# A change to a kernel

A Trainium2 kernel in raw Bass. Each change is traced through the code before it is run; then its result is given, and at the end why.

## The inputs

From the reference program:

~~~python
kernel_name = 'mk_adaln_attn_ffn_d1_seqx_r8_5ad9c4'
~~~

The reference program's inputs, by name, type and shape:

~~~text
x: float32 [128, 32, 256]
cond_2048: float32 [128, 256]
L0_cond_rms_weight: float32 [256]
L0_cond_Wk: float32 [256, 256]
L0_cond_Wo: float32 [256, 256]
L0_cond_ln_gamma: float32 [256]
L0_cond_ln_beta: float32 [256]
L0_attn_W_attn: float32 [256, 768]
L0_attn_b_attn: float32 [768]
L0_attn_W_proj: float32 [256, 256]
L0_attn_b_proj: float32 [256]
L0_cond2_W_ih: float32 [256, 768]
L0_cond2_W_hh: float32 [256, 768]
L0_cond2_b_ih: float32 [768]
L0_cond2_b_hh: float32 [768]
L0_ffn_weight: float32 [256, 256]
L0_ffn_scale_weight: float32 [256]
L0_ffn_bias: float32 [256]
~~~

## The kernel

This version passes the check below. Parts that the changes do not touch are left out, as marked.

~~~python
from contextlib import ExitStack
import numpy as np
import concourse.bass as bass
from concourse import mybir
ALU = mybir.AluOpType
ACT = mybir.ActivationFunctionType
AX_X = mybir.AxisListType.X
F32 = mybir.dt.float32
I32 = mybir.dt.int32
F32R = mybir.dt.float32r
B, S, E = 128, 32, 256
NH, HD = 32, 8
NBLK = 8
P = 128
C = E // P
TB = P // S
GT = 4
GB = GT * TB
NG = B // GB
NT = B // TB
HG = 4
RH = 2
KH = P // RH // 8
NQ = NH // HG
HW = NQ // 2
GC = GT * P
GH = 2
TH = GT // GH
# ... lines 29 to 32 left out
SCALE = float(np.float32(1.0) / np.sqrt(np.float32(HD)))
QUADS = S // 4
CHAINS = ((0,), (1,), (2, 3, 4), (5, 6, 7))
CW = max(len(c) for c in CHAINS)
EARLY = 6
DMA = 16
# ... lines 39 to 41 left out
V_GAMMA, V_BETA, V_BPROJ, V_FFNB, V_BIH, V_BHH, V_BQ, V_BK, V_BV = 0, 2, 4, 6, 8, 14, 20, 22, 24
NVEC = 26
R_Q, R_RMS, R_FSC = range(3)
NROW = 3
def shape_constants():
# ... lines 47 to 53 left out
    share = np.zeros((P, GC), np.float32)
# ... lines 55 to 58 left out
    head_key = np.where(np.arange(P)[:, None] // S == np.arange(HG), key, 0.0)
# ... lines 60 to 63 left out
K_HEAD_KEY = K_SHARE + GC
NCONST = K_HEAD_KEY + HG
def adaln_attn_gru_ffn(nc, x_tok, x_feat, cond_t, wkwo, wqkv, wp, wih, whh, wf, vecs, rows, consts, v_dram, out):
    ctx = ExitStack()
    with ctx:
        def sb(name, shape, dt=F32):
            return ctx.enter_context(nc.sbuf_tensor(name, shape, dt))
        def sem(name):
            return ctx.enter_context(nc.semaphore(name))
        xf = sb("xf", [P, C, NG, S, GB])
        yT_r = [sb(f"yT_r{k}", [P, C, GC], F32R) for k in range(2)]
        mx = sb("mx", [P, 2, NH])
        rden = sb("rden", [P, NH])
        on = sb("on", [P, E])
# ... lines 78 to 82 left out
        ssq = sb("ssq", [P, NG])
        dotq = sb("dotq", [P, NG])
        rinv = sb("rinv", [P, NG])
        cs = sb("cs", [P, NG])
# ... lines 87 to 89 left out
        wcol = sb("wcol", [P, NG])
        ra = sb("ra", [P, MH])
        share_r = sb("share_r", [P, GC], F32R)
# ... lines 93 to 105 left out
        w_ih = sb("w_ih", [P, C, 3 * E])
        w_hh = sb("w_hh", [P, C, 3 * E])
        vec = sb("vec", [P, NVEC])
# ... lines 109 to 114 stand in the diff
        w_qkv_r = [sb(f"w_qkv_r{k}", [P, C, 3 * E], F32R) for k in range(2)]
        with ExitStack() as first_group_only:
            w_qkv = first_group_only.enter_context(nc.sbuf_tensor("w_qkv", [P, C, 3 * E], F32))
            kw_ahead = first_group_only.enter_context(nc.sbuf_tensor("kw_ahead", [P, NG + 1, E], F32))
            blkT_odd = first_group_only.enter_context(nc.sbuf_tensor("blkT_odd", [P, C, GB, NBLK], F32))
        w_ih_r = [sb(f"w_ih_r{k}", [P, C, 3 * E], F32R) for k in range(2)]
        w_f_r = [sb(f"w_f_r{k}", [P, C, E], F32R) for k in range(2)]
        with ExitStack() as attention_only:
            kbd = attention_only.enter_context(nc.sbuf_tensor("kbd", [P, C, KH, GC], F32))
            vbd = attention_only.enter_context(nc.sbuf_tensor("vbd", [P, HG + 1, GH, TB, TH * VW], F32))
            qn = attention_only.enter_context(nc.sbuf_tensor("qn", [P, 2, C, GC], F32))
            kn = attention_only.enter_context(nc.sbuf_tensor("kn", [P, C, GC], F32))
            vn = attention_only.enter_context(nc.sbuf_tensor("vn", [P, GH, HG, TH * VW], F32))
            sc = attention_only.enter_context(nc.sbuf_tensor("sc", [P, 2, NH * S], F32))
# ... lines 129 to 135 stand in the diff
        zc = sb("zc", [P, C, B])
        zh = sb("zh", [P, C, B])
        npre = sb("npre", [P, C, B])
# ... lines 139 to 142 left out
        Q_COLS, K_COLS, V_COLS = (slice(m * E, (m + 1) * E) for m in range(3))
# ... lines 144 to 147 left out
        share = kst[:, K_SHARE:K_SHARE + GC]
        head_key = kst[:, K_HEAD_KEY:K_HEAD_KEY + HG]
        ps_s = ctx.enter_context(nc.psum_tensor("ps_s", [P, 1024], F32))
        ps_t = ctx.enter_context(nc.psum_tensor("ps_t", [P, 1024], F32))
        ps_o = ctx.enter_context(nc.psum_tensor("ps_o", [P, 512], F32))
        ps_m = ctx.enter_context(nc.psum_tensor("ps_m", [P, 512], F32))
        ps_a = ctx.enter_context(nc.psum_tensor("ps_a", [P, 1024], F32))
        l_xf = [sem(f"l_xf{k}") for k in range(NG)]
# ... lines 156 to 158 left out
        l_qkv = sem("l_qkv")
        l_wp = sem("l_wp")
# ... lines 161 to 193 left out
        eps_added = sem("eps_added")
        std_done = sem("std_done")
        mean_neg = sem("mean_neg")
# ... lines 197 to 208 stand in the diff
        k_mm = sem("k_mm")
        v_mm = sem("v_mm")
        q_out = sem("q_out")
        k_out = sem("k_out")
# ... lines 213 to 229 left out
        w_ready = sem("w_ready")
# ... lines 231 to 249 left out
        f_mm = sem("f_mm")
        f_out = sem("f_out")
        stored = [[sem(f"stored{q}_{m}") for m in range(C)] for q in range(2)]
# ... lines 253 to 259 stand in the diff
        def product_bank(k):
            return {0: ps_a[:, 0:512], 1: ps_m[:, :], 2: ps_t[:, 0:512], 3: ps_t[:, 512:1024],
                    4: ps_s[:, 512:1024], 5: ps_m[:, :]}.get(k, ps_a[:, 0:512])
# ... lines 263 to 270 left out
        def gate_bank(which, m):
            return {"r": ps_s, "z": ps_t, "n": ps_a}[which][:, m * 512:(m + 1) * 512]
# ... lines 273 to 287 left out
        def _(sp):
            def load_x(k):
                sp.dma_start(xf[:, :, k, :, :].rearrange("p c t b -> p c (t b)"), x_feat[k]).then_inc(l_xf[k], DMA)
            load_x(0)
            sp.dma_start(w_kwo[:, :, :], wkwo).then_inc(l_kwo, DMA)
            sp.dma_start(row[:, :, :], rows).then_inc(l_small, DMA)
            sp.dma_start(vec[:, :], vecs).then_inc(l_small, DMA)
            sp.dma_start(kst[:, :], consts).then_inc(l_small, DMA)
            load_x(1)
            load_x(2)
            sp.dma_start(xg[:, :, :], x_group(0)).then_inc(l_xg, DMA)
            load_x(3)
            sp.dma_start(w_qkv[:, :, :], wqkv).then_inc(l_qkv, DMA)
            sp.dma_start(w_p[:, :, :], wp).then_inc(l_wp, DMA)
            for k in range(4, NG):
                load_x(k)
            for dst, src in ((w_ih, wih), (w_hh, whh), (w_f, wf)):
                sp.dma_start(dst[:, :, :], src).then_inc(l_gru, DMA)
            sp.dma_start(hT[:, 1, :, :], cond_t).then_inc(l_gru, DMA)
            def load_k(k, half):
                cols = slice(half * TH * P, (half + 1) * TH * P)
                for h in range(KH):
                    sp.dma_start(kbd[h:P:KH, :, h, cols], kn[h:P:KH, :, cols]).then_inc(k_in[half], DMA)
            def save_v(k, half):
                sp.dma_start(v_dram[bass.ds(k, 1), half, :, :, :].rearrange("o h p n -> p (o h) n"),
                             vn[:, half, :, :]).then_inc(v_saved, DMA)
            def load_v(k, half):
                for h in range(HG):
                    sp.dma_start(vbd[32 * h:32 * h + 32, h, half, :, :],
                                 v_dram[bass.ds(k, 1), half, h, :, :].rearrange("o (b s) n -> s (o b) n", b=TB)
                                 ).then_inc(v_in[half], DMA)
            sp.wait_ge(z_done, 2)
            sp.dma_start(xg[:, :, :], x_group(1)).then_inc(l_xg, DMA)
            sp.wait_ge(zeroed, 1)
            sp.wait_ge(k_out, C)
# ... lines 323 to 328 left out
            sp.wait_ge(v_saved, 2 * DMA)
            load_v(0, 0)
            load_v(0, 1)
            def group_loads(g, norm_ahead):
                if norm_ahead:
                    sp.wait_ge(z_done, 2 * g + 4)
                    sp.dma_start(xg[:, :, :], x_group(g + 2)).then_inc(l_xg, DMA)
                sp.wait_ge(k_out, 2 * g + 4)
# ... lines 337 to 342 left out
                sp.wait_ge(v_saved, 2 * DMA * g + 3 * DMA)
# ... lines 344 to 348 left out
                sp.wait_ge(v_saved, 2 * DMA * g + 4 * DMA)
                load_v(g + 1, 1)
            for g in range(NG - 1):
                group_loads(g, g + 2 < NG)
            def store(f, m):
                sp.wait_ge(f_out, 4 * C * f + 4 * m + 4)
                sp.dma_start(out[f, :, m, :], ost[:, f % 2, m, :]).then_inc(stored[f % 2][m], DMA)
            def store_last(half):
                f = QUADS - 1
                cols = slice(2 * half * B, (2 * half + 2) * B)
                sp.wait_ge(f_out, 4 * C * f + 4 * half + 4)
                sp.dma_start(out[f, :, :, cols], ost[:, f % 2, :, cols]).then_inc(stored[f % 2][half], DMA)
# ... lines 361 to 365 left out
            for q in range(2):
                for m in range(C):
                    sp.wait_ge(stored[q][m], DMA * (QUADS // 2))
        @block.gpsimd
        def _(pool):
# ... lines 371 to 377 left out
            def inverse_std(k):
                pool.wait_ge(bn_done, 2 * k + 4)
                pool.wait_ge(y_done, GT * k)
                nc.gpsimd.tensor_tensor(rstd[:, :], mv[:, :, 1], eps_t[:, :], ALU.add).then_inc(eps_added, 1)
                nc.gpsimd.tensor_tensor(centre[:, :], mv[:, :, 0], minus_one[:, :], ALU.mult).then_inc(mean_neg, 1)
# ... lines 383 to 386 left out
                nc.gpsimd.tensor_tensor(centre[:, :], centre[:, :], rstd[:, :], ALU.mult).then_inc(centre_done, 1)
# ... lines 388 to 391 left out
                                        ALU.pow).then_inc(std_done, 1)
            def inverse_rms(j):
                cols = slice(CHAINS[j][0], CHAINS[j][-1] + 1)
# ... lines 395 to 406 stand in the diff
                    pool.wait_ge(kw_mm, k - 1)
                for c in range(C):
                    if k > 1:
                        pool.wait_ge(blk_sum, C * (k - 1) + c + 1)
                    four = xf[:, c, k, :, :].rearrange("p (n a w) b -> p n a w b", a=2, w=2)
                    nc.gpsimd.tensor_tensor(blk_pair[:, c, :, :, :], four[:, :, :, 0, :], four[:, :, :, 1, :],
                                            ALU.add).then_inc(blk_half, 1)
                for c in range(C):
                    pool.wait_ge(blk_half, C * (k - 1) + c + 1)
                    nc.gpsimd.tensor_tensor(blkT(k)[:, c, :, :].rearrange("p b n -> p n b"), blk_pair[:, c, :, 0, :],
                                            blk_pair[:, c, :, 1, :], ALU.add).then_inc(blk_sum, 1)
            def fill_ones():
                ones = vbd[:, HG, :, :, :].rearrange("p f b (n d) -> p (f b n) d", d=HD)
                pool.wait_ge(vbd_zero, 1)
                pool.wait_ge(l_small, 3 * DMA)
                nc.gpsimd.tensor_copy(ones[:, :, 0:HG], head_key.unsqueeze(1).to_broadcast([P, GT * TB * NQ, HG])
# ... lines 423 to 435 left out
            def softmax_shift(n):
                _, kept, shifted, m = halves(n % 2)[1]
                pool.wait_ge(sc_max, 2 * n + 2)
                nc.gpsimd.tensor_tensor(shifted, kept, m.unsqueeze(2).to_broadcast([P, NH // 2, S]),
                                        ALU.subtract).then_inc(sc_sub[1], 1)
            def rest_of_gru_weights(i):
# ... lines 442 to 444 left out
                nc.gpsimd.tensor_tensor(w_r[1], w, w_r[0], ALU.subtract).then_inc(w_lo, 1)
            softmax_shift(0)
            for g in range(NG):
                for i in range(GT):
# ... lines 449 to 456 stand in the diff
                        block_sums(g + EARLY)
                    if i == 2 and g + 2 < NG:
                        inverse_std(g + 2)
                    if g == NG - 2 and i > 0:
                        rest_of_gru_weights(i - 1)
        @block.scalar
        def _(act):
            def copy_out(dst, src):
                return nc.scalar.activation(dst, src, ACT.Copy)
            def cond_out(k):
# ... lines 467 to 469 left out
                copy_out(keys_and_outs(k), product_bank(k).rearrange("p (a e) -> p a e", a=2)).then_inc(kw_out, 1)
            def round_proj(k, bank, first=False):
# ... lines 472 to 476 left out
                copy_out(proj_r[0:MH, :], bank).then_inc(proj_hi, 1)
# ... lines 478 to 481 left out
            def normalise_tokens(k, tiles=range(GT)):
                act.wait_ge(std_done, k + 2 if k else tiles[0] // TH + 1)
                act.wait_ge(centre_done, k + 2 if k else tiles[0] // TH + 1)
# ... lines 485 to 497 stand in the diff
                    act.wait_ge(sc_mm, 2 * GT * (k - 1))
                nc.scalar.activation(qn[:, k % 2, m, :], ps_a[:, m * GC:(m + 1) * GC], ACT.Identity,
                                     bias=bq[:, m:m + 1], scale=SCALE).then_inc(q_out, 1)
            def k_chunk(k, m):
                act.wait_ge(k_mm, C * k + m + 1)
                if m == 0 and k >= 1:
# ... lines 504 to 510 stand in the diff
                    act.wait_ge(v_saved, 2 * DMA * k)
                nc.scalar.activation(vn[:, half, :, :].rearrange("p h (t w) -> p t h w", t=TH),
                                     ps_a[:, half * 512:(half + 1) * 512].rearrange("p (t h w) -> p t h w", t=TH, h=HG),
                                     ACT.Identity, scale=key_factor).then_inc(v_out, 1)
            def softmax_exp(n, p):
                for h in range(2):
                    act.wait_ge(sc_sub[h], n + 1)
                    part = sc[:, p, h * 512:(h + 1) * 512]
                    nc.scalar.activation(part, part, ACT.Exp).then_inc(sc_exp, 1)
            def probs_out(n):
                for h in range(2):
                    act.wait_ge(pt_mm, 2 * n + h + 1)
                    act.wait_ge(pv_mm, n)
                    copy_out(pT[:, h * HW:(h + 1) * HW, :].rearrange("p q n -> p (q n)"),
                             ps_t[:, h * 512:(h + 1) * 512]).then_inc(pt_out, 1)
            def attn_out(n):
# ... lines 527 to 533 stand in the diff
            cond_out(0)
            act.wait_ge(l_small, 3 * DMA)
            copy_out(share_r[:, :], share).then_inc(share_ready, 1)
            copy_out(masked[:, :].rearrange("p (h k) -> p h k", k=S),
# ... lines 538 to 540 left out
            act.wait_ge(l_qkv, DMA)
            round_weights(K_COLS)
            round_weights(Q_COLS)
            cond_out(1)
            normalise_tokens(0, (0, 1))
# ... lines 546 to 555 stand in the diff
            round_proj(1, proj_ps_1)
            act.wait_ge(w_ready, 1)
            q_chunk(0, 0)
            q_chunk(0, 1)
# ... lines 560 to 562 left out
            cond_out(5)
            softmax_exp(0, 0)
            def tile_step(g, i):
# ... lines 566 to 578 stand in the diff
                if i == 0 and g in (0, 2):
                    cond_exp(2 + g // 2)
                if i == 0 and not last_group:
                    k_chunk(g + 1, 1)
                if i == 1 and not last_group:
                    q_chunk(g + 1, 0)
                    q_chunk(g + 1, 1)
                if i == 1 and g + 2 < NG:
                    round_proj(g + 2, proj_ps)
                if i == 2 and not last_group:
                    v_half(g + 1, 0)
                    v_half(g + 1, 1)
                if i == 3 and g + 2 < NG:
                    normalise_tokens(g + 2)
                if i == 3 and g + EARLY < NG:
                    cond_out(g + EARLY)
                if n + 1 < NT:
# ... lines 596 to 602 stand in the diff
                        copy_out(w_ih_r[0][:, i, :], w_ih[:, i, :]).then_inc(w_hi, 1)
                    else:
                        copy_out(w_f_r[0][:, :, :], w_f[:, :, :]).then_inc(w_hi, 1)
            for g in range(NG):
                for i in range(GT):
                    tile_step(g, i)
            nc.scalar.activation(table_probe[:, :], vec[:, 0:1], ACT.Sigmoid)
            attn_out(NT - 1)
            def sigmoid(t, gate):
                dst, mm, done, b0 = {"r": (rg, g_r, s_r, 0), "z": (zg, g_z, s_z, 2)}[gate]
                act.wait_ge(mm, t + 1)
                for c in range(C):
                    nc.scalar.activation(dst[:, c, :], gate_part(gate, c, t), ACT.Sigmoid,
                                         bias=brz[:, b0 + c:b0 + c + 1]).then_inc(done, 1)
# ... lines 617 to 620 left out
            def round_state(t):
# ... lines 622 to 625 left out
                copy_out(h_r[0][:, f % 2, :, slot * B:(slot + 1) * B], hT[:, t % 2, :, :]).then_inc(h_hi, 1)
            def round_input(u):
                for c in range(C):
                    copy_out(x_pair(x_r[0], c, u).rearrange("p (t g b) -> p t g b", t=2, g=NG), step_pair(c, u)
# ... lines 630 to 633 left out
            act.wait_ge(w_ready, 3)
# ... lines 635 to 644 left out
        def _(dve):
            dve.wait_ge(l_xf[0], DMA)
            for c in range(C):
                nc.vector.tensor_reduce(blkT(0)[:, c, :, :].rearrange("p b n -> p n b"),
                                        xf[:, c, 0, :, :].rearrange("p (n w) b -> p n b w", w=S // NBLK),
# ... lines 650 to 656 stand in the diff
                nc.vector.tensor_tensor_reduce(out=junk[:, 0, :], in0=keys, in1=keys, scale=1.0, scalar=0.0,
                                               op0=ALU.mult, op1=ALU.add, accum_out=ssq[:, col]).then_inc(kw_red, 1)
                nc.vector.tensor_tensor_reduce(out=junk[:, 1, :], in0=keys, in1=wqr[:, :], scale=1.0, scalar=0.0,
                                               op0=ALU.mult, op1=ALU.add, accum_out=dotq[:, col]).then_inc(kw_red, 1)
            def cond_mean(j):
                cols = slice(CHAINS[j][0], CHAINS[j][-1] + 1)
                dve.wait_ge(kw_red, 2 * CHAINS[j][-1] + 2)
                nc.vector.tensor_scalar(rinv[:, cols], ssq[:, cols], 1.0 / E, EPS, ALU.mult, ALU.add).then_inc(c_mean, 1)
            def cond_scores(j):
                cols = slice(CHAINS[j][0], CHAINS[j][-1] + 1)
                dve.wait_ge(c_pow, j + 1)
                nc.vector.tensor_tensor(cs[:, cols], dotq[:, cols], rinv[:, cols], ALU.mult).then_inc(c_dot, 1)
# ... lines 669 to 672 left out
            def cond_shift(j):
                w, row_ps, cTv, top, _ = chain_rows(j)
                dve.wait_ge(c_row, j + 1)
                nc.vector.tensor_reduce(top, row_ps, axis=AX_X, op=ALU.max).then_inc(c_max, 1)
                dve.wait_ge(c_max, j + 1)
                nc.vector.tensor_tensor(cTv, row_ps, top.unsqueeze(2).to_broadcast([w, GB, NBLK]),
                                        ALU.subtract).then_inc(c_sub, 1)
            def cond_normalise(j):
                w, _, cTv, _, total = chain_rows(j)
                dve.wait_ge(c_exp, j + 1)
                nc.vector.tensor_reduce(total, cTv, axis=AX_X, op=ALU.add).then_inc(c_sum, 1)
# ... lines 684 to 686 left out
                nc.vector.tensor_tensor(cTv, cTv, total.unsqueeze(2).to_broadcast([w, GB, NBLK]),
                                        ALU.mult).then_inc(c_wt, 1)
# ... lines 689 to 692 left out
            def select_blocks(k):
# ... lines 694 to 699 left out
                nc.vector.tensor_scalar(ra[:, :], member, weights, None, ALU.mult).then_inc(ra_ready, 1)
            def rest_of_proj(k, bank):
                dve.wait_ge(proj_hi, k + 1)
                nc.vector.tensor_tensor(proj_r[LO_ROW:MH, :], bank[LO_ROW:MH, :], proj_r[LO_ROW:MH, :],
                                        ALU.subtract).then_inc(proj_lo, 1)
            def add_proj_half(k, h, banks):
                if h == 0:
                    dve.wait_ge(l_xg, DMA * (k + 1))
                    dve.wait_ge(yt_mm, C * k)
                dve.wait_ge(r_mm, 2 * k + h + 1)
                nc.vector.tensor_tensor(y[:, 2 * h:2 * h + 2, :].rearrange("p t e -> p (t e)"),
                                        xg[:, 2 * h:2 * h + 2, :].rearrange("p t e -> p (t e)"),
                                        banks[:, h * 512:(h + 1) * 512], ALU.add).then_inc(z_done, 1)
# ... lines 713 to 715 left out
            def token_stats_half(h):
# ... lines 717 to 726 left out
                part = slice(h * TH, (h + 1) * TH)
                dve.wait_ge(bn_done, 2 * h + 2)
                nc.vector.tensor_scalar(rstd[:, part], mv[:, part, 1], EPS, None, ALU.add).then_inc(eps_added, 1)
            def centre_half(h):
                part = slice(h * TH, (h + 1) * TH)
                dve.wait_ge(std_done, h + 1)
                nc.vector.scalar_tensor_tensor(centre[:, part], mv[:, part, 0], -1.0, rstd[:, part],
                                               ALU.mult, ALU.mult).then_inc(centre_done, 1)
# ... lines 735 to 739 left out
            def mean_and_variance(k):
                dve.wait_ge(bn_done, 2 * k + 3)
                nc.vector.memset(carrier[:, 2:3], 0.0)
                for i in range(GT):
# ... lines 744 to 758 stand in the diff
                        dve.wait_ge(sc_sub[h], n)
                    dve.wait_ge(sc_mm, 2 * n + h + 1)
                    nc.vector.memset(carrier[:, h:h + 1], 0.0)
                    nc.vector.copy_predicated(kept, keep.unsqueeze(1).to_broadcast([P, NH // 2, S]),
                                              ps_s[:, h * 512:(h + 1) * 512].rearrange("p (h k) -> p h k", k=S)
# ... lines 764 to 768 left out
            def softmax_shift(n, p):
                _, kept, shifted, m = halves(p)[0]
                dve.wait_ge(sc_max, 2 * n + 1)
                nc.vector.tensor_tensor(shifted, kept, m.unsqueeze(2).to_broadcast([P, NH // 2, S]),
                                        ALU.subtract).then_inc(sc_sub[0], 1)
            def normalise(n):
                dve.wait_ge(pv_mm, n + 1)
                o5 = ps_o[:, 0:NQ * 40].rearrange("p (q s d) -> p q s d", q=NQ, s=HG + 1)
                nc.vector.reciprocal(rden[:, :].rearrange("p (q s) -> p q s", s=HG),
                                     o5[:, :, HG, 0:HG]).then_inc(den_inv, 1)
                dve.wait_ge(den_inv, n + 1)
                nc.vector.tensor_tensor(
                    on[:, :].rearrange("p (q s d) -> p q s d", q=NQ, s=HG), o5[:, :, 0:HG, :],
                    rden[:, :].rearrange("p (q s) -> p q s", s=HG).unsqueeze(3).to_broadcast([P, NQ, HG, HD]),
                    ALU.mult).then_inc(o_norm, 1)
            def residual(n, g, i):
                dve.wait_ge(x1_mm, n + 1)
                for c in range(C):
                    xs = xf[:, c, bass.ds(g, 1), :, i * TB:(i + 1) * TB].rearrange("p o t b -> p (o b) t")
                    nc.vector.scalar_tensor_tensor(
                        xs, ps_m[:, E + c * P:E + (c + 1) * P].rearrange("p (b t) -> p b t", b=TB),
                        b_out[:, c:c + 1], xs, ALU.add, ALU.add).then_inc(x1_out, 1)
# ... lines 791 to 793 left out
            cond_scores(0)
            cond_shift(0)
# ... lines 796 to 798 left out
            add_proj_half(0, 0, ps_a)
            token_stats_half(0)
            add_proj_half(0, 1, ps_a)
            centre_half(0)
            token_stats_half(1)
# ... lines 804 to 823 stand in the diff
            select_blocks(1)
            rest_of_weights(3, V_COLS)
            rest_of_proj(1, proj_ps_1)
            cond_sums(4)
            cond_mean(2)
            add_proj(1, ps_t)
            token_stats(1)
            mean_and_variance(1)
            cond_scores(2)
# ... lines 833 to 836 left out
            def gru_constants():
                dve.wait_ge(l_gru, 4 * DMA)
                nc.vector.tensor_tensor(w_f[:, :, :], w_f[:, :, :], row[:, R_FSC, :].unsqueeze(1).to_broadcast([P, C, E]),
                                        ALU.mult).then_inc(w_ready, 1)
                nc.vector.tensor_tensor(brz[:, :], vec[:, V_BIH:V_BIH + 4], vec[:, V_BHH:V_BHH + 4],
                                        ALU.add).then_inc(w_ready, 1)
            def tile_step(g, i):
                n = GT * g + i
                norm_ahead = g + 2 < NG
                if n > 0:
                    normalise(n - 1)
                if i == 0 and g + 5 < NG:
                    cond_sums(g + 5)
                if i == 0 and g == 2:
                    cond_mean(3)
                if i == 1 and g in (0, 2):
# ... lines 853 to 858 stand in the diff
                    cond_scores(3)
                if i == 1 and g in (0, 2):
                    keep_weights(2 + g // 2)
# ... lines 862 to 868 left out
                if i == 0 and g in (0, 2):
                    cond_shift(2 + g // 2)
# ... lines 871 to 878 left out
            for g in range(NG):
# ... lines 880 to 882 left out
            residual(NT - 1, NG - 1, GT - 1)
            def state(t):
# ... lines 885 to 888 left out
                for c in range(C):
                    dve.wait_ge(s_r, C * t + c + 1)
                    nc.vector.scalar_tensor_tensor(rg[:, c, :], ps_o[:, c * B:(c + 1) * B],
                                                   vec[:, V_BHH + 4 + c:V_BHH + 5 + c], rg[:, c, :],
                                                   ALU.add, ALU.mult).then_inc(rh_done, 1)
                for c in range(C):
                    dve.wait_ge(rh_done, C * t + c + 1)
                    nc.vector.scalar_tensor_tensor(npre[:, c, :], gate_part("n", c, t),
                                                   vec[:, V_BIH + 4 + c:V_BIH + 5 + c], rg[:, c, :],
                                                   ALU.add, ALU.add).then_inc(npre_done, 1)
                dve.wait_ge(s_z, C * t + C)
                nc.vector.tensor_scalar(zc[:, :, :], zg[:, :, :], -1.0, 1.0, ALU.mult, ALU.add).then_inc(zc_done, 1)
                nc.vector.tensor_tensor(zh[:, :, :], zg[:, :, :], old, ALU.mult).then_inc(zh_done, 1)
                dve.wait_ge(zc_done, t + 1)
                for c in range(C):
                    dve.wait_ge(n_done, C * t + c + 1)
                    nc.vector.tensor_tensor(ng[:, c, :], ng[:, c, :], zc[:, c, :], ALU.mult).then_inc(nz_done, 1)
                dve.wait_ge(zh_done, t + 1)
                for c in range(C):
                    dve.wait_ge(nz_done, C * t + c + 1)
                    nc.vector.tensor_tensor(new[:, c, :], ng[:, c, :], zh[:, c, :], ALU.add).then_inc(h_done, 1)
            def rest_of_state(t):
                f, part = t // 4, slice(t % 4 * B, (t % 4 + 1) * B)
                dve.wait_ge(h_hi, t + 1)
                nc.vector.tensor_tensor(h_r[1][:, f % 2, :, part], hT[:, t % 2, :, :], h_r[0][:, f % 2, :, part],
                                        ALU.subtract).then_inc(h_lo, 1)
            def rest_of_input(u):
                for c in range(C):
                    dve.wait_ge(x_hi, C * u + c + 1)
                    lo, hi = (x_pair(x, c, u).rearrange("p (t g b) -> p t g b", t=2, g=NG)
                              for x in (x_r[1], x_r[0]))
                    nc.vector.tensor_tensor(lo, step_pair(c, u), hi, ALU.subtract).then_inc(x_lo, 1)
            def emit_step(f, m, e, src):
                nc.vector.scalar_tensor_tensor(
# ... lines 923 to 925 left out
                    ALU.add, ALU.add).then_inc(f_out, 1)
            def emit(f, m):
                if f >= 2:
                    dve.wait_ge(stored[f % 2][m], DMA * (f // 2))
# ... lines 930 to 932 left out
            def emit_last(half, bank):
                f = QUADS - 1
                dve.wait_ge(f_mm, C * f + half + 1)
                if half == 0:
                    for m in range(C):
                        dve.wait_ge(stored[f % 2][m], DMA * (f // 2))
# ... lines 939 to 957 left out
        def _(pe):
# ... lines 959 to 988 left out
            def transpose_y(k):
                pe.wait_ge(z_done, 2 * k + 2)
                if 2 <= k < NG - EARLY + 2:
                    pe.wait_ge(kw_out, k + EARLY - 1)
                for c in range(C):
                    for i in range(GT):
                        pe.wait_ge(y_done, GT * k + i + 1)
                        last = nc.tensor.transpose(ps_a[:, c * 512 + i * P:c * 512 + (i + 1) * P],
                                                   y[:, i, c * P:(c + 1) * P], ident)
                    last.then_inc(yt_mm, 1)
            def transpose_first_y():
                pe.wait_ge(z_done, 2)
                for i in range(GT):
                    pe.wait_ge(y_done, i + 1)
                    for c in range(C):
                        last = nc.tensor.transpose(ps_a[:, c * 512 + i * P:c * 512 + (i + 1) * P],
                                                   y[:, i, c * P:(c + 1) * P], ident)
                        if i == GT - 1:
# ... lines 1007 to 1017 stand in the diff
                                                        w_qkv_r[a][:, c, E + m * P:E + (m + 1) * P], yT_r[b][:, c, :],
                                                        start=(a == b == c == 0), stop=(b == 1 and c == C - 1))
                        if lo:
                            last.then_inc(k_mm, 1)
            def project_qk(k, first_col, done, m):
                bank = ps_a[:, m * GC:(m + 1) * GC]
                for a, b in ((0, 0), (1, 0), (0, 1)):
                    if b == 1:
                        pe.wait_ge(yt_lo, C * k + C)
                    for c in range(C):
                        last = nc.tensor.matmul(bank, w_qkv_r[a][:, c, first_col + m * P:first_col + (m + 1) * P],
                                                yT_r[b][:, c, :], start=(a == b == c == 0), stop=(b == 1 and c == C - 1))
                last.then_inc(done, 1)
            def project_v(k, h):
                for i in (2 * h, 2 * h + 1):
                    for c in range(C):
                        for a, b in ((0, 0), (1, 0), (0, 1)):
                            last = nc.tensor.matmul(ps_a[:, i * E:(i + 1) * E], yT_r[a][:, c, i * P:(i + 1) * P],
# ... lines 1036 to 1051 stand in the diff
                    project_qk(k, 0, q_mm, h)
                elif i == 2:
                    pe.wait_ge(q_out, 2 * k + h + 1)
                    if 0 < k < NG - 1:
                        pe.wait_ge(z_done, 2 * k + 2 + h + 1)
                    project_v(k, h)
            def scores(n, g, i, first=False):
                pe.wait_ge(k_in[i // 2], KH * DMA * (g + 1))
# ... lines 1060 to 1062 left out
                for c in range(C):
                    for r in range(RH):
                        rows = slice(r * P // RH, (r + 1) * P // RH)
                        for b in range(TB):
                            cols = slice(i * P + b * S, i * P + (b + 1) * S)
                            out_cols = slice((r * C + c) * KH * S, (r * C + c + 1) * KH * S)
                            last = nc.tensor.matmul(ps_s[b * S:(b + 1) * S, out_cols], qn[rows, g % 2, c, cols],
                                                    kbd[rows, c, :, cols], start=True, stop=True,
# ... lines 1071 to 1082 left out
            def probs_v(n, g, i):
                pe.wait_ge(v_in[i // 2], HG * DMA * (g + 1))
                pe.wait_ge(pt_out, 2 * n + 2)
                for q in range(NQ):
# ... lines 1087 to 1093 left out
            def transpose_attn(n):
                pe.wait_ge(o_norm, n + 1)
                for c in range(C):
                    last = nc.tensor.transpose(ps_m[:, c * P:(c + 1) * P], on[:, c * P:(c + 1) * P], ident)
# ... lines 1098 to 1111 left out
            pe.wait_ge(l_kwo, DMA)
            block_products(0)
            keep_warm(4)
            pe.wait_ge(l_small, 3 * DMA)
# ... lines 1116 to 1118 left out
            pe.wait_ge(kw_out, 1)
            batch_proj(0, proj_ps)
            block_product(1, 0)
# ... lines 1122 to 1145 stand in the diff
            scores(0, 0, 0, first=True)
            block_products(5)
            def from_state(t, gates, first=False):
                old = hT[:, (t + 1) % 2, :, :]
                for which in gates:
                    done = {"r": g_r, None: g_n, "z": g_z}[which]
                    col = {"r": 0, "z": E, None: 2 * E}[which]
                    for c in range(C):
                        for m in range(C):
                            dst = gate_part(which, m, t) if which else ps_o[:, m * B:(m + 1) * B]
                            last = nc.tensor.matmul(dst, w_hh[:, c, col + m * P:col + (m + 1) * P], old[:, c, :],
# ... lines 1157 to 1159 left out
                    if not first:
                        last.then_inc(done, 1)
            def tile_step(g, i):
                n = GT * g + i
                last_group, norm_ahead = g + 1 == NG, g + 2 < NG
                if i == 0 and not last_group:
# ... lines 1166 to 1172 left out
                if norm_ahead and i == 2:
                    pe.wait_ge(q_out, 2 * g + 4)
                    spread_proj(g + 2, ps_a)
# ... lines 1176 to 1182 left out
                if i < 3 and not last_group:
                    work_ahead(g + 1, i, 0)
                    work_ahead(g + 1, i, 1)
                if g + EARLY < NG and i == 3:
# ... lines 1187 to 1194 left out
                if n == NT - 1:
                    pe.wait_ge(l_gru, 4 * DMA)
                    pe.wait_ge(sc_out, 2 * NT)
                    from_state(0, ("r",), first=True)
            for g in range(NG):
# ... lines 1200 to 1237 left out
            def ffn_last(half, bank):
                f = QUADS - 1
                cols = slice(2 * half * B, (2 * half + 2) * B)
                pe.wait_ge(h_lo, 4 * f + 2 * half + 2)
                for m in range(C):
                    last = exact_product(bank[:, 2 * m * B:(2 * m + 2) * B], w_f_r, m * P,
                                         [h[:, f % 2, :, cols] for h in h_r], first=(m == 0))
# ... lines 1245 to 1286 left out
def kernel(x, cond_2048, L0_cond_rms_weight, L0_cond_Wk, L0_cond_Wo, L0_cond_ln_gamma, L0_cond_ln_beta,
           L0_attn_W_attn, L0_attn_b_attn, L0_attn_W_proj, L0_attn_b_proj, L0_cond2_W_ih, L0_cond2_W_hh,
# ... lines 1289 to 1293 left out
    wa, ba = a["L0_attn_W_attn"], a["L0_attn_b_attn"]
    def chunks(w):
        return w.reshape(C, P, -1).transpose(1, 0, 2)
    def qk_cols(w):
        return w.reshape(-1, RH, C, KH, HD).transpose(0, 2, 1, 4, 3).reshape(-1, E)
    def v_cols(w):
        return w.reshape(-1, NQ, HG, HD).transpose(0, 2, 1, 3).reshape(-1, E)
    def feature(v):
        return v.reshape(-1, P).T
    vecs = np.concatenate([feature(a[n]) for n in (
        "L0_cond_ln_gamma", "L0_cond_ln_beta", "L0_attn_b_proj", "L0_ffn_bias", "L0_cond2_b_ih", "L0_cond2_b_hh")]
        + [feature(qk_cols(ba[0:E])[0]), feature(qk_cols(ba[E:2 * E])[0]), feature(ba[2 * E:])], 1)
    rows = np.stack([cond[1], a["L0_cond_rms_weight"], a["L0_ffn_scale_weight"]])
    ins = {
        "x_tok": x.reshape(B * S // P, P, E),
        "x_feat": x.reshape(NG, GB, S, C, P).transpose(0, 4, 3, 2, 1).reshape(NG, P, C, S * GB),
        "cond_t": chunks(cond.T),
        "wkwo": np.concatenate([chunks(a["L0_cond_Wk"].T), chunks(a["L0_cond_Wo"].T)], 2),
        "wqkv": np.concatenate([chunks(qk_cols(wa[:, 0:E])), chunks(qk_cols(wa[:, E:2 * E])),
                                chunks(v_cols(wa[:, 2 * E:]))], 2),
        "wp": chunks(a["L0_attn_W_proj"]),
        "wih": chunks(a["L0_cond2_W_ih"]),
        "whh": chunks(a["L0_cond2_W_hh"]),
        "wf": chunks(a["L0_ffn_weight"].T),
        "vecs": vecs,
        "rows": np.broadcast_to(rows[None], (P, NROW, E)),
        "consts": shape_constants(),
# ... lines 1321 to 1328 left out
    v_dram = nc.dram_tensor("v_dram", (NG, GH, HG, P, TH * VW), F32, kind="Internal").ap()
    adaln_attn_gru_ffn(nc, *args, v_dram, out)
    r = run_bass_kernel_spmd(nc, [arrays], core_ids=[0])
    got = r.results[0]["out_feat"]
    return got.reshape(QUADS, P, C, 4, B).transpose(4, 0, 3, 2, 1).reshape(B, S, E)
~~~

## The check

Each version is built for the chip and then run in the instruction-level simulator with its race detector on. The run must end, and the outputs must be finite and agree with the reference within bounds. A version can fail by a data race, a semaphore race, a deadlock, NaN or inf, wrong values, a read of memory that it has not written, or a refusal by the build. The simulator fills memory that was never written with NaN and refuses most reads of bytes that still belong to an earlier tile. The race detector takes semaphore waits and drains, with what follows from them, as order. Queue order serves between TensorE's matmuls and transposes, except in the row-tile case below; on another engine it does not order a compute instruction's write after an earlier compute instruction's read, whatever the distance. It also counts as data races, when nothing orders them, two engines on one PSUM bank and 32-partition quadrant, reads included; two matmuls from different row tiles of one tiling mode into one bank and quadrant; and two Pool instructions in which different Q7 cores both read or both write the same 16 partitions, the cores being counted from each operand's start partition. A wait on an engine's compute instruction covers its earlier compute instructions. Most reads of SBUF or PSUM bytes last written under another tensor's name are refused, padding included.

## Change 1, to the kernel above

~~~diff
--- before.py
+++ after.py
@@ -109,6 +109,7 @@
         brz = sb("brz", [P, 4])
         row = sb("row", [P, NROW, E])
         bq = sb("bq", [P, C])
+        b_qkv = sb("b_qkv", [P, 3 * C])
         b_out = sb("b_out", [P, C])
         kst = sb("kst", [P, NCONST])
         hT = sb("hT", [P, 2, C, B])
@@ -129,7 +130,6 @@
             pT = attention_only.enter_context(nc.sbuf_tensor("pT", [P, NQ, P], F32))
             xg = attention_only.enter_context(nc.sbuf_tensor("xg", [P, GT, E], F32))
             y = attention_only.enter_context(nc.sbuf_tensor("y", [P, GT, E], F32))
-            yT = attention_only.enter_context(nc.sbuf_tensor("yT", [P, C, GC], F32))
             masked = attention_only.enter_context(nc.sbuf_tensor("masked", [P, NH * S], F32))
         rg = sb("rg", [P, C, B])
         zg = sb("zg", [P, C, B])
@@ -197,12 +197,13 @@
         centre_done = sem("centre_done")
         y_done = sem("y_done")
         yt_mm = sem("yt_mm")
-        yt_out = sem("yt_out")
         yt_hi = sem("yt_hi")
         yt_lo = sem("yt_lo")
         wqkv_hi = sem("wqkv_hi")
         wqkv_lo = sem("wqkv_lo")
         v_saved = sem("v_saved")
+        beta_mm = sem("beta_mm")
+        b_qkv_done = sem("b_qkv_done")
         bv_mm = sem("bv_mm")
         b_out_done = sem("b_out_done")
         q_mm = sem("q_mm")
@@ -253,7 +254,8 @@
         block = ctx.enter_context(nc.Block())
         proj_ps = ps_a[0:MH, 0:E]
         proj_ps_1 = ps_s[0:MH, 0:E]
-        bias_ps = ps_s[:, 0:C]
+        shift_ps = ps_s[:, 0:3 * C]
+        bias_ps = ps_s[:, 3 * C:4 * C]
         warm_ps = ps_s[:, 512:768]
         def blkT(k):
             return (blkT_even, blkT_odd)[k % 2]
@@ -395,12 +397,6 @@
                 pool.wait_ge(c_mean, j + 1)
                 nc.gpsimd.tensor_tensor(rinv[:, cols], rinv[:, cols], minus_half[:, 0:len(CHAINS[j])],
                                         ALU.pow).then_inc(c_pow, 1)
-            def rest_of_y(k):
-                for c in range(C):
-                    pool.wait_ge(yt_hi, C * k + c + 1)
-                    pool.wait_ge(yt_out, C * k + c + 1)
-                    nc.gpsimd.tensor_tensor(yT_r[1][:, c, :], yT[:, c, :], yT_r[0][:, c, :],
-                                            ALU.subtract).then_inc(yt_lo, 1)
             def block_sums(k):
                 pool.wait_ge(l_xf[k], DMA)
                 if k > 1:
@@ -449,8 +445,6 @@
                     n = GT * g + i
                     if i == 0 and g == 2:
                         inverse_rms(3)
-                    if i == 0 and g + 1 < NG:
-                        rest_of_y(g + 1)
                     if n + 1 < NT:
                         softmax_shift(n + 1)
                     if i == 1 and g + EARLY < NG:
@@ -485,13 +479,9 @@
                 for i in tiles:
                     nc.scalar.activation(y[:, i, :], y[:, i, :], ACT.Identity, bias=centre[:, i:i + 1],
                                          scale=rstd[:, i:i + 1]).then_inc(y_done, 1)
-            def transpose_out(k, c, dst, out_sem):
+            def round_y(k, c):
                 act.wait_ge(yt_mm, C * k + c + 1)
-                if k == 0 and c == 1:
-                    act.wait_ge(yt_out, 1)
-                nc.scalar.activation(dst[:, c, :], ps_a[:, c * 512:(c + 1) * 512], ACT.Identity,
-                                     bias=vec[:, V_BETA + c:V_BETA + c + 1],
-                                     scale=vec[:, V_GAMMA + c:V_GAMMA + c + 1]).then_inc(out_sem, 1)
+                copy_out(yT_r[0][:, c, :], ps_a[:, c * 512:(c + 1) * 512]).then_inc(yt_hi, 1)
             def q_chunk(k, m):
                 act.wait_ge(q_mm, C * k + m + 1)
                 if m == 0 and k >= 2:
@@ -504,7 +494,7 @@
                     for half in range(GH):
                         act.wait_ge(k_in[half], KH * DMA * k)
                 nc.scalar.activation(kn[:, m, :], ps_a[:, m * GC:(m + 1) * GC], ACT.Identity,
-                                     bias=vec[:, V_BK + m:V_BK + m + 1], scale=1.0).then_inc(k_out, 1)
+                                     bias=b_qkv[:, C + m:C + m + 1], scale=1.0).then_inc(k_out, 1)
             def v_half(k, half):
                 act.wait_ge(v_mm, 2 * k + half + 1)
                 if half == 0:
@@ -527,7 +517,9 @@
                 act.wait_ge(ot_mm, n + 1)
                 copy_out(oT[:, :, :].rearrange("p c n -> p (c n)"), ps_m[:, 0:E]).then_inc(ot_out, 1)
             def round_weights(cols):
-                copy_out(w_qkv_r[0][:, :, cols], w_qkv[:, :, cols]).then_inc(wqkv_hi, 1)
+                for c in range(C):
+                    nc.scalar.activation(w_qkv_r[0][:, c, cols], w_qkv[:, c, cols], ACT.Identity,
+                                         scale=vec[:, V_GAMMA + c:V_GAMMA + c + 1]).then_inc(wqkv_hi, 1)
             act.wait_ge(warm_zeros, 1)
             copy_out(vbd[:, :, :, :, :].rearrange("p f h b n -> p (f h b) n"),
                      oT[:, 0, :].unsqueeze(1).to_broadcast([P, (HG + 1) * GH * TB, TH * VW])).then_inc(vbd_zero, 1)
@@ -546,10 +538,11 @@
             round_weights(V_COLS)
             normalise_tokens(0, (2, 3))
             cond_out(2)
-            transpose_out(0, 0, yT_r[0], yt_hi)
-            transpose_out(0, 1, yT_r[0], yt_hi)
+            round_y(0, 0)
+            round_y(0, 1)
             cond_out(3)
             cond_exp(1)
+            act.wait_ge(b_qkv_done, 1)
             k_chunk(0, 0)
             k_chunk(0, 1)
             cond_out(4)
@@ -566,13 +559,10 @@
                 n = GT * g + i
                 last_group = g + 1 == NG
                 if i == 0 and not last_group:
-                    transpose_out(g + 1, 0, yT_r[0], yt_hi)
-                    transpose_out(g + 1, 0, yT, yt_out)
-                    transpose_out(g + 1, 1, yT_r[0], yt_hi)
+                    round_y(g + 1, 0)
+                    round_y(g + 1, 1)
                 if n > 0:
                     attn_out(n - 1)
-                if i == 0 and not last_group:
-                    transpose_out(g + 1, 1, yT, yt_out)
                 probs_out(n)
                 if i == 0 and not last_group:
                     k_chunk(g + 1, 0)
@@ -596,7 +586,7 @@
                     softmax_exp(n + 1, (n + 1) % 2)
                 if g == NG - 2 and i <= C:
                     if i == 0:
-                        act.wait_ge(wqkv_lo, 3)
+                        act.wait_ge(wqkv_lo, 3 * C)
                         act.wait_ge(proj_mm, NG)
                         act.wait_ge(w_ready, 2)
                     if i < C:
@@ -650,7 +640,6 @@
                                         axis=AX_X, op=ALU.add).then_inc(blk_sum, 1)
             dve.wait_ge(l_small, 3 * DMA)
             nc.vector.tensor_tensor(wqr[:, :], row[:, R_Q, :], row[:, R_RMS, :], ALU.mult).then_inc(wq_done, 1)
-            nc.vector.tensor_scalar(bq[:, :], vec[:, V_BQ:V_BQ + C], SCALE, None, ALU.mult).then_inc(w_ready, 1)
             def cond_sums(k):
                 keys, col = block_keys(k), slice(k, k + 1)
                 dve.wait_ge(kw_out, k + 1)
@@ -744,15 +733,22 @@
                     last = nc.vector.bn_aggr(mv[:, i, :], st[:, i, :])
                 last.then_inc(bn_done, 1)
             def rest_of_weights(done, cols):
-                dve.wait_ge(wqkv_hi, done)
-                nc.vector.tensor_tensor(w_qkv_r[1][:, :, cols], w_qkv[:, :, cols], w_qkv_r[0][:, :, cols],
-                                        ALU.subtract).then_inc(wqkv_lo, 1)
-            def whole_y(c, order):
-                dve.wait_ge(yt_mm, c + 1)
-                if order == 2:
-                    dve.wait_ge(yt_hi, c + 1)
-                nc.vector.tensor_scalar(yT[:, c, :], ps_a[:, c * 512:(c + 1) * 512], vec[:, V_GAMMA + c:V_GAMMA + c + 1],
-                                        vec[:, V_BETA + c:V_BETA + c + 1], ALU.mult, ALU.add).then_inc(yt_out, 1)
+                for c in range(C):
+                    dve.wait_ge(wqkv_hi, C * (done - 1) + c + 1)
+                    nc.vector.scalar_tensor_tensor(
+                        w_qkv_r[1][:, c, cols], w_qkv[:, c, cols], vec[:, V_GAMMA + c:V_GAMMA + c + 1],
+                        w_qkv_r[0][:, c, cols], ALU.mult, ALU.subtract).then_inc(wqkv_lo, 1)
+            def rest_of_y(k):
+                for c in range(C):
+                    dve.wait_ge(yt_hi, C * k + c + 1)
+                    nc.vector.tensor_tensor(yT_r[1][:, c, :], ps_a[:, c * 512:(c + 1) * 512], yT_r[0][:, c, :],
+                                            ALU.subtract).then_inc(yt_lo, 1)
+            def all_biases():
+                dve.wait_ge(beta_mm, 1)
+                nc.vector.tensor_tensor(b_qkv[:, :], shift_ps, vec[:, V_BQ:V_BQ + 3 * C],
+                                        ALU.add).then_inc(b_qkv_done, 1)
+                dve.wait_ge(b_qkv_done, 1)
+                nc.vector.tensor_scalar(bq[:, :], b_qkv[:, 0:C], SCALE, None, ALU.mult).then_inc(w_ready, 1)
             def softmax_mask(n, p, first=False):
                 for h, kept, _, _ in halves(p):
                     if not first:
@@ -804,20 +800,15 @@
             cond_sums(1)
             centre_half(1)
             cond_mean(1)
+            all_biases()
+            rest_of_weights(1, K_COLS)
+            cond_scores(1)
+            rest_of_weights(2, Q_COLS)
+            rest_of_y(0)
+            cond_shift(1)
             dve.wait_ge(bv_mm, 1)
             nc.vector.tensor_tensor(b_out[:, :], bias_ps, vec[:, V_BPROJ:V_BPROJ + C],
                                     ALU.add).then_inc(b_out_done, 1)
-            rest_of_weights(1, K_COLS)
-            cond_scores(1)
-            rest_of_weights(2, Q_COLS)
-            whole_y(1, 1)
-            whole_y(0, 2)
-            for c in range(C):
-                dve.wait_ge(yt_out, C - c)
-                dve.wait_ge(yt_hi, c + 1)
-                nc.vector.tensor_tensor(yT_r[1][:, c, :], yT[:, c, :], yT_r[0][:, c, :],
-                                        ALU.subtract).then_inc(yt_lo, 1)
-            cond_shift(1)
             cond_sums(2)
             cond_normalise(1)
             cond_sums(3)
@@ -853,6 +844,8 @@
                     cond_normalise(2 + g // 2)
                 if n + 1 < NT:
                     softmax_mask(n + 1, (n + 1) % 2)
+                if i == 0 and g + 1 < NG:
+                    rest_of_y(g + 1)
                 if norm_ahead and i == 2:
                     add_proj(g + 2, ps_a)
                 if i == 0 and g == 2:
@@ -1007,11 +1000,9 @@
                             last.then_inc(yt_mm, 1)
             def first_keys():
                 pe.wait_ge(yt_hi, C)
-                pe.wait_ge(yt_out, C)
                 for lo in range(2):
-                    if lo:
-                        pe.wait_ge(yt_lo, C)
                     for m in range(C):
+                        pe.wait_ge(yt_lo, C if lo else m + 1)
                         for a, b in (((0, 0), (1, 0)), ((0, 1),))[lo]:
                             for c in range(C):
                                 last = nc.tensor.matmul(ps_a[:, m * GC:(m + 1) * GC],
@@ -1036,16 +1027,29 @@
                                                     w_qkv_r[b][:, c, 2 * E:3 * E], start=(a == b == c == 0),
                                                     stop=(b == 1 and c == C - 1))
                 last.then_inc(v_mm, 1)
+            def norm_shift():
+                for part in range(3):
+                    for m in range(C):
+                        for c in range(C):
+                            if part < 2:
+                                w = w_qkv[:, c, part * E + m * P:part * E + (m + 1) * P]
+                            else:
+                                w = w_qkv[:, c, V_COLS].rearrange("p (h q d) -> p q h d", h=HG, q=NQ)[
+                                    :, m * NQ // C:(m + 1) * NQ // C, :, :]
+                            last = nc.tensor.matmul(shift_ps[:, part * C + m:part * C + m + 1], w,
+                                                    vec[:, V_BETA + c:V_BETA + c + 1], start=(c == 0), stop=(c == C - 1))
+                last.then_inc(beta_mm, 1)
             def value_bias():
+                pe.wait_ge(b_qkv_done, 1)
                 for m in range(C):
                     for c in range(C):
                         last = nc.tensor.matmul(bias_ps[:, m:m + 1], w_p[:, c, m * P:(m + 1) * P],
-                                                vec[:, V_BV + c:V_BV + c + 1], start=(c == 0), stop=(c == C - 1))
+                                                b_qkv[:, 2 * C + c:2 * C + c + 1], start=(c == 0), stop=(c == C - 1))
                 last.then_inc(bv_mm, 1)
             def work_ahead(k, i, h):
                 if i == 0:
                     pe.wait_ge(yt_hi, C * k + C)
-                    pe.wait_ge(yt_out, C * k + h + 1)
+                    pe.wait_ge(yt_lo, C * k + h + 1)
                     project_qk(k, E, k_mm, h)
                 elif i == 1:
                     pe.wait_ge(k_out, 2 * k + h + 1)
@@ -1122,24 +1126,26 @@
             pe.wait_ge(share_ready, 1)
             spread_proj(0, ps_a)
             block_product(1, 1)
-            pe.wait_ge(l_wp, DMA)
-            value_bias()
+            pe.wait_ge(l_qkv, DMA)
+            norm_shift()
             block_products(2)
             block_products(3)
             transpose_first_y()
             cond_row(1)
             block_products(4)
-            pe.wait_ge(wqkv_lo, 1)
+            pe.wait_ge(wqkv_lo, C)
             first_keys()
             cond_col(1)
-            pe.wait_ge(wqkv_lo, 2)
+            pe.wait_ge(l_wp, DMA)
+            value_bias()
+            pe.wait_ge(wqkv_lo, 2 * C)
             work_ahead(0, 1, 0)
             pe.wait_ge(b_out_done, 1)
             batch_proj(1, proj_ps_1)
             work_ahead(0, 1, 1)
             pe.wait_ge(kw_out, 4)
             spread_proj(1, ps_t)
-            pe.wait_ge(wqkv_lo, 3)
+            pe.wait_ge(wqkv_lo, 3 * C)
             work_ahead(0, 2, 0)
             work_ahead(0, 2, 1)
             pe.wait_ge(kw_out, 5)
~~~

### Trace

1. The diff, hunk by hunk.
 - `b_qkv` [P, 6] is added to SBUF; `yT` [P, C, GC] goes.
 - Semaphore `yt_out` goes; `beta_mm` and `b_qkv_done` come.
 - `shift_ps = ps_s[:, 0:6]` is new, and `bias_ps` moves to columns 6:8 of the same bank.
 - Pool: `rest_of_y` and its call go.
 - ACT: `transpose_out` becomes `round_y`, a plain copy of `ps_a`. The `k_chunk` bias becomes `b_qkv[:, C + m]`. `round_weights` is split per c with a gamma scale. A wait on `b_qkv_done` is added, and `wqkv_lo` 3 becomes `3 * C`.
 - DVE: the early `bq` goes. `rest_of_weights` is split per c, `rest_of_y` is added, and `all_biases` is added. In the prologue `b_out` moves from before `rest_of_weights(1, ...)` to after `cond_shift(1)`.
 - PE: `first_keys` and `work_ahead` wait on `yt_lo`. `norm_shift` stands where `value_bias` stood, and `value_bias` moves after `cond_col(1)`.

2. Does the algebra hold? The keys become `w*gamma` times normalised y, plus `W^T beta + b`. `vec[:, V_BQ:V_BQ + 6]` covers columns 20 to 25, that is BQ, BK and BV, matching parts 0, 1 and 2. For the q and k parts, the `w_qkv` columns and the biases both pass through `qk_cols`. For v the columns are stored (h q d) and the bias in feature order (q h d). The view `p (h q d) -> p q h d`, sliced 4m to 4m+4 over q, gives 4*4*8 = 128 columns in feature order. The value columns are right.

3. Are the new operands legal? `scale=vec[:, V_GAMMA + c:...]` is a [P,1] scalar. `scalar_tensor_tensor` in `rest_of_weights` reads three SBUF operands on all 128 partitions, so its inputs start in one quadrant. `rest_of_y` reads one PSUM tensor, and so does `all_biases`; the Trainium skill's PSUM page allows VectorE one PSUM input. The matmul in `norm_shift` has a stationary operand with three free dims and 128 columns. No refusal shows.

4. Who writes the new operands first? `b_qkv` is written by `all_biases`, and ACT waits `b_qkv_done` 1 before `k_chunk(0, 0)`. PE waits for it in `value_bias`. `bq` follows `dve.wait_ge(b_qkv_done, 1)` and raises `w_ready`, which ACT awaits before `q_chunk(0, 0)`. `vec` is covered by `l_small` on ACT, DVE and PE, and `w_qkv` by `pe.wait_ge(l_qkv, DMA)`.

5. Weight counts. K gives `wqkv_hi` 1, 2; Q gives 3, 4; V gives 5, 6. `rest_of_weights(2, ...)` waits 3 then 4, and `(3, ...)` waits 5 then 6. PE waits `wqkv_lo` 2, 4, 6. These agree.

6. `ps_a` reuse. For k = 0, `round_y(0, 0)` raises `yt_hi` to 1, then DVE subtracts bank 0 and raises `yt_lo` to 1. `first_keys` writes bank m after `pe.wait_ge(yt_lo, C if lo else m + 1)`, so both readers of bank m have finished. For g + 1 = 1, `work_ahead(1, 0, h)` waits `yt_lo` 2 + h + 1, that is 3 for h = 0 and 4 for h = 1. At k = NG - 1 the formula is the same. ACT and DVE on one bank are ordered by `yt_hi`. No collision there.

7. `ps_s` bank 0. `norm_shift` writes columns 0:6 and DVE reads them after `beta_mm`. `value_bias` writes only after `b_qkv_done`, and `batch_proj(1, proj_ps_1)` waits `b_out_done`. Each two-matmul group finishes before the next one starts, so clearing `has_written` over the bank harms nothing.

8. Does `w_qkv` stay live for PE? `w_ih_r` takes the freed space. ACT's later writes stand behind `b_qkv_done`, which follows `beta_mm`. The new read is covered.

9. Now the moved block: can DVE and PE wait on each other in the prologue? The DVE order after the change is:
 `all_biases()`, `rest_of_weights(1, K_COLS)`, `cond_scores(1)`, `rest_of_weights(2, Q_COLS)`, `rest_of_y(0)`, `cond_shift(1)`, then `dve.wait_ge(bv_mm, 1)`, `b_out`, `cond_sums(2)`, `cond_normalise(1)`.
 The PE order is:
 `norm_shift()`, products 2 and 3, `transpose_first_y()`, `cond_row(1)`, product 4, `first_keys()`, `cond_col(1)`, `value_bias()`.
 The first half runs. `cond_row(1)` comes after scores that DVE computes before any wait on `bv_mm`; `cond_shift(1)` then has its `c_row`. `first_keys` needs `wqkv_lo` 2 and `yt_lo` 2, both raised before DVE's wait.

10. Then PE reaches `cond_col(1)`. Its body is left out. The printed neighbours show its place: `cond_shift` writes `cTv` in row form, ACT exponentiates it, and `cond_normalise` multiplies `cTv` in place with `.then_inc(c_wt, 1)`. In the steady loop `cond_normalise(2 + g // 2)` comes first and `keep_weights(2 + g // 2)` later. In the prologue `select_blocks(1)`, which uses `weights`, follows `cond_normalise(1)`. Turning the normalised rows back into columns is the stage between them, so `cond_col(1)` needs `c_wt` at 2.

11. By hand: `c_wt` stands at 1 from chain 0. The second increment is in `cond_normalise(1)`, which DVE issues only after passing `dve.wait_ge(bv_mm, 1)`. The sole increment of `bv_mm` is `last.then_inc(bv_mm, 1)` in `value_bias`, which PE issues after `cond_col(1)`. PE therefore holds at `c_wt` 2 and DVE at `bv_mm` 1. Neither queue can step past its wait. In the old order `value_bias` stood before `block_products(2)`, so `bv_mm` was raised well before `cond_col(1)`.

12. Could another engine break the ring? ACT's `cond_exp(1)` raises `c_exp`, but DVE is not yet there to use it. Pool raises neither semaphore. If `cond_col` lacked the wait, it would read rows that DVE multiplies in place, which would be a race instead; the passing version makes that reading unlikely.

13. Weighing. The algebra, counts, PSUM reuse and new operands close. The ring between `cond_col(1)` before `value_bias()` on PE and `bv_mm` before `cond_normalise(1)` on DVE holds on every schedule, subject only to the unprinted wait in `cond_col`. The forecast is a deadlock in the prologue.

Verdict before the run: it deadlocks (chance of passing: 6 in 100).

### Result

The version was refused by the build.

~~~text
AssertionError: matmul: the stationary operand (lhsT) lowers to [[1536, 128], [8, 4], [64, 4], [1, 8]], which must be a [K, M] pattern with exactly one free dimension (got 4 dims including the partition dim); slice or rearrange lhsT so its free dims merge (the compiler back end: "RHS AP can only have one free dimension")
  line 1336, in kernel: adaln_attn_gru_ffn(nc, *args, v_dram, out)
  line 950, in adaln_attn_gru_ffn: @block.tensor
  line 1130, in _: norm_shift()
  line 1039, in norm_shift: last = nc.tensor.matmul(shift_ps[:, part * C + m:part * C + m + 1], w,
~~~

## Trying a fix

The build refuses the `lhsT` of `norm_shift` for having more than one free dimension. In [[1536, 128], [8, 4], [64, 4], [1, 8]], 1536 is the `w_qkv` row `C * 3 * E`, over 128 partitions; the rest are q, h and d, from the value branch the change added. Steps 8, 64, 1 cannot merge, and step 3 wrongly let them through. The fix lays the 128 columns contiguous in feature order before the matmul. `w_p` fixes that order, so a reordered copy is made in `kn`, idle until ACT passes `b_qkv_done`. The `part < 2` slices are already contiguous. Steps 9 to 11 name a second fault: PE at `cond_col(1)` and DVE at `bv_mm` likely hold each other, so `b_out` goes after `cond_normalise(1)`.

~~~diff
--- before.py
+++ after.py
@@ -532,4 +532,7 @@
             round_proj(0, proj_ps, first=True)
             act.wait_ge(l_qkv, DMA)
+            for c in range(C):
+                copy_out(kn[:, c, 0:E].rearrange("p (q h d) -> p q h d", q=NQ, h=HG),
+                         w_qkv[:, c, V_COLS].rearrange("p (h q d) -> p q h d", h=HG, q=NQ))
             round_weights(K_COLS)
             round_weights(Q_COLS)
@@ -807,10 +810,10 @@
             rest_of_y(0)
             cond_shift(1)
+            cond_sums(2)
+            cond_normalise(1)
+            cond_sums(3)
             dve.wait_ge(bv_mm, 1)
             nc.vector.tensor_tensor(b_out[:, :], bias_ps, vec[:, V_BPROJ:V_BPROJ + C],
                                     ALU.add).then_inc(b_out_done, 1)
-            cond_sums(2)
-            cond_normalise(1)
-            cond_sums(3)
             select_blocks(1)
             rest_of_weights(3, V_COLS)
@@ -1035,6 +1038,5 @@
                                 w = w_qkv[:, c, part * E + m * P:part * E + (m + 1) * P]
                             else:
-                                w = w_qkv[:, c, V_COLS].rearrange("p (h q d) -> p q h d", h=HG, q=NQ)[
-                                    :, m * NQ // C:(m + 1) * NQ // C, :, :]
+                                w = kn[:, c, m * P:(m + 1) * P]
                             last = nc.tensor.matmul(shift_ps[:, part * C + m:part * C + m + 1], w,
                                                     vec[:, V_BETA + c:V_BETA + c + 1], start=(c == 0), stop=(c == C - 1))
@@ -1128,4 +1130,5 @@
             block_product(1, 1)
             pe.wait_ge(l_qkv, DMA)
+            pe.wait_ge(wqkv_hi, 1)
             norm_shift()
             block_products(2)
~~~

The value operand becomes 128 contiguous columns of `kn`. `wqkv_hi` 1 comes from an ACT instruction behind both copies, and `k_chunk(0, 0)` overwrites `kn` only after `b_qkv_done`, hence after the matmuls. No space or semaphore is added. The moved `b_out` still precedes `select_blocks(1)`. The risk lies in left-out lines: PE may place the next scores after its `yt_lo` wait while DVE masks them before `rest_of_y`, or a bank may be shared. Passing is more likely than not. Chance of passing: 70 in 100.

The patched version passed the check.

The run confirms that `kn` as a contiguous operand cures the refusal; the patched version was not run on a chip. No run tested the moved `b_out` alone, so the ring, which rests on the left-out body of `cond_col`, stays likely and unproven. The price is two more ACT copies before `round_weights(K_COLS)` and a wait that ties `norm_shift` to ACT. Carrying the (h q d) order through `on`, `wp` and the v bias would need no copy.

## Why change 1 failed

The rule that decides is that a matmul's stationary operand may have one free dimension; it comes from the message. Before the change no stationary operand in the printed lines was a rearranged view: `value_bias` took plain slices of `w_p`, already in feature order, and the v bias came from `vec` in that order, so nothing had to be reordered on the chip.

The assertion stops the build, so nothing is simulated.

On a chip. The build refuses this version, so no program exists and nothing reaches a chip.

The trace in hindsight. Step 3 went wrong. It described "a stationary operand with three free dims and 128 columns" and closed with "No refusal shows". The strides could have been formed from the rearrange in `norm_shift`. Step 2 did the count 4*4*8 = 128 and checked values only, not the form of the pattern.

Steps 9 to 11 found a likely ring, which the refusal kept from being run. The patched version does not have it, since its wait on `bv_mm` stands after `cond_normalise(1)`, so its pass neither confirms nor refutes the ring. Step 13 ranked it first, although a refusal by the build comes before any simulated deadlock. Step 13 also repeated the fault of step 3 when it counted the new operands among the things that close.

To carry over. When a change passes a rearranged view as a matmul's stationary operand, write out its step and count pairs and check that the free dims merge into one; a product of 128 columns does not show it.
